# A change to a kernel

A Trainium2 kernel in raw Bass. Each change is traced through the code before it is run; then its result is given, and at the end why.

## The inputs

From the reference program:

~~~python
kernel_name = 'mk_macaron_d1_jaxref_r8_63a2c7'
_drawn_inputs = setup_inputs
def setup_inputs(seed: int=0):
    np.random.seed(seed)
    _w = jnp.asarray
    def _L0_attn_setup():
        import jax, jax.numpy as jnp
        import numpy as np
        HEADS = 16
        DIM_HEAD = 64
        key = jax.random.key(seed)
        ks = jax.random.split(key, 5)
        b, n, dim = (4, 256, 128)
        return {'x': jax.random.normal(ks[0], (b, n, dim), dtype=jnp.float32), 'Wq': jax.random.normal(ks[1], (dim, HEADS * DIM_HEAD), dtype=jnp.float32) * dim ** (-0.5), 'Wkv': jax.random.normal(ks[2], (dim, DIM_HEAD), dtype=jnp.float32) * dim ** (-0.5), 'null_kv': jax.random.normal(ks[3], (DIM_HEAD,), dtype=jnp.float32), 'Wout': jax.random.normal(ks[4], (HEADS * DIM_HEAD, dim), dtype=jnp.float32) * (HEADS * DIM_HEAD) ** (-0.5)}
    _L0_attn_in = _L0_attn_setup()
    def _L0_ffn_setup():
        import jax, jax.numpy as jnp
        import numpy as np
        N_HEADS = 16
        NUM_EXPERTS = 4
        TOP_K = 2
        D_MODEL = 128
        GATE_HID = 128
        key = jax.random.key(seed)
        ks = jax.random.split(key, 12)
        B, T, C, E = (2, 128, D_MODEL, NUM_EXPERTS)
        s = 1.0 / np.sqrt(C)
        return {'hidden_states': jax.random.normal(ks[0], (B, T, C), jnp.float32), 'Wq': jax.random.normal(ks[1], (E, C, C), jnp.float32) * s, 'bq': jnp.zeros((E, C), jnp.float32), 'Wk': jax.random.normal(ks[2], (E, C, C), jnp.float32) * s, 'bk': jnp.zeros((E, C), jnp.float32), 'Wv': jax.random.normal(ks[3], (E, C, C), jnp.float32) * s, 'bv': jnp.zeros((E, C), jnp.float32), 'Wg1': jax.random.normal(ks[4], (C, GATE_HID), jnp.float32) * s, 'bg1': jnp.zeros((GATE_HID,), jnp.float32), 'Wg2': jax.random.normal(ks[5], (GATE_HID, E), jnp.float32) / np.sqrt(GATE_HID), 'bg2': jnp.zeros((E,), jnp.float32), 'Wo': jax.random.normal(ks[6], (C, C), jnp.float32) * s, 'bo': jnp.zeros((C,), jnp.float32)}
    _L0_ffn_in = _L0_ffn_setup()
    _d = {'L0_attn_x': _L0_attn_in['x'], 'L0_attn_Wq': _L0_attn_in['Wq'], 'L0_attn_Wkv': _L0_attn_in['Wkv'], 'L0_attn_null_kv': _L0_attn_in['null_kv'], 'L0_attn_Wout': _L0_attn_in['Wout'], 'L0_ffn_Wq': _L0_ffn_in['Wq'], 'L0_ffn_bq': _L0_ffn_in['bq'], 'L0_ffn_Wk': _L0_ffn_in['Wk'], 'L0_ffn_bk': _L0_ffn_in['bk'], 'L0_ffn_Wv': _L0_ffn_in['Wv'], 'L0_ffn_bv': _L0_ffn_in['bv'], 'L0_ffn_Wg1': _L0_ffn_in['Wg1'], 'L0_ffn_bg1': _L0_ffn_in['bg1'], 'L0_ffn_Wg2': _L0_ffn_in['Wg2'], 'L0_ffn_bg2': _L0_ffn_in['bg2'], 'L0_ffn_Wo': _L0_ffn_in['Wo'], 'L0_ffn_bo': _L0_ffn_in['bo']}
    _x0 = _d['L0_attn_x']
    _d['L0_attn_x'] = jax.random.normal(jax.random.fold_in(jax.random.key(seed), 1), (2, 1024, 128), dtype=_x0.dtype)
    del _x0
    return _d
def setup_inputs(seed=0):
    import zlib
    import numpy as np
    out = dict(_drawn_inputs(seed))
    spreads = {'L0_ffn_bq': (0.0, 0.8),
     'L0_ffn_bk': (0.0, 2.0),
     'L0_ffn_bv': (0.0, 0.1),
     'L0_ffn_bg1': (0.0, 2.0),
     'L0_ffn_bg2': (0.0, 0.8),
     'L0_ffn_bo': (0.0, 0.1)}
    factors = {'L0_ffn_Wg1': 8.0}
    for name, (base, spread) in spreads.items():
        noise = np.random.default_rng([zlib.crc32(name.encode()), seed]).standard_normal(out[name].shape)
        drawn = base * np.exp(spread * noise) if base else spread * noise
        out[name] = jnp.asarray(drawn.astype(out[name].dtype))
    for name, factor in factors.items():
        out[name] = (out[name] * factor).astype(out[name].dtype)
    return out
~~~

## The kernel

This version passes the check below. Parts that the changes do not touch are left out, as marked.

~~~python
from contextlib import ExitStack
import concourse.bass as bass
from concourse import mybir
F32 = mybir.dt.float32
BF16 = mybir.dt.bfloat16
ALU = mybir.AluOpType
ACT = mybir.ActivationFunctionType
AX = mybir.AxisListType.X
P = 128
C = 128
EPS = 1e-5
def build(nc, x_in, a_wq, a_wkv, a_null, a_wout, f_wq, f_bq, f_wk, f_bk, f_wv, f_bv,
          f_wg1, f_bg1, f_wg2, f_bg2, f_wo, f_bo, out):
    B, T, _ = x_in.shape
    NT = T // P
    HALF = 512
    E = f_wq.shape[0]
    FH = 16
    FD = C // FH
    F_SCALE = float(FD) ** -0.5
    UNITS = B * FH
    NB = 4
    SHIFT = 7
    AH, AD = 16, a_wkv.shape[1]
    PAIRS = AH // 2
    A_SCALE = float(AD) ** -0.5
    KEYS = T + 1
    RING = 8
    A_LAG = 4
    MASKED = -1e30
    with ExitStack() as ctx:
        def sb(name, shape, dt=F32):
            return ctx.enter_context(nc.sbuf_tensor(name, shape, dt))
        def sem(name):
            return ctx.enter_context(nc.semaphore(name))
        q_parts_dram = nc.dram_tensor("q_parts_dram", [UNITS, 3, FD, T], BF16)
        k_parts_dram = nc.dram_tensor("k_parts_dram", [UNITS, 3, FD, T], BF16)
        o_dram = nc.dram_tensor("o_dram", [UNITS, FD, 2, 4, HALF], F32)
# ... lines 39 to 80 left out
        ARENA = 159 * 256 + 128
# ... lines 82 to 90 left out
            assert at[0] <= ARENA, at[0]
            if dt != F32:
                flat = flat.bitcast(dt)[:, 0:n]
            if len(shape) == 1:
                return flat
            names = "abcdef"[:len(shape)]
            return flat.rearrange(f"p ({' '.join(names)}) -> p {' '.join(names)}", **dict(zip(names, shape)))
        k_a = carve([B, KEYS + 1], BF16)
        k_b = carve([B, KEYS + 1], BF16)
        av = carve([B, NT, AD])
        q_part = carve([3, T], BF16)
        q_rest = carve([T])
        Q_S_AT = at[0]
        q_s = carve([2, 2, 3, T], BF16)
        a_probs = carve([RING, KEYS + 3])
        PROBS_T_AT = at[0]
        probs_T = [carve([2, 4 * (qh + 1), HALF]) for qh in range(2)]
        o_T = carve([PAIRS, T])
        at[0] = PROBS_T_AT
        kvf = carve([KEYS + 1])
        kvr = carve([KEYS + 1])
        at[0] = 0
        qkf = carve([2, T])
        qkr = carve([2, T])
        at[0] = Q_S_AT
        q_stack = carve([NB, T], BF16)
        k_stack = carve([NB, T], BF16)
        v_unit = carve([NB, NT, 32])
        parts = carve([2, 3, T], BF16)
        v_all = carve([UNITS, NT, FD])
        o_unit = carve([2, HALF])
        ytmp = carve([4, C])
        assert at[0] <= PROBS_T_AT
        at[0] = PROBS_T_AT
        probs = carve([2 * NT, HALF])
        o_all = carve([B, 2, 2, T])
        num = carve([B, T])
        den = carve([B, T])
        ps = ctx.enter_context(nc.psum_tensor("ps", [P, 8, HALF], F32))
        EXP_BANK = [0, 1, 2] * 5 + [1]
        MAX_BANK = [3, 5]
        PV_BANK = 7
        S_BANK = [3, 0]
        GATE_BANK = [6, 1]
        T_BANK = [5, 6]
        w_loaded = sem("w_loaded")
        aw_loaded = sem("aw_loaded")
        wq_loaded = [sem(f"wq_loaded_{k}") for k in range(2)]
        act_waited = sem("act_waited")
        kv_done = sem("kv_done")
        av_done = sem("av_done")
        av_ready = sem("av_ready")
        kvf_ready = sem("kvf_ready")
        kvr_ready = sem("kvr_ready")
        k_split = sem("k_split")
        k3_ready = sem("k3_ready")
        keys_ready = sem("keys_ready")
        proj_done = sem("proj_done")
        q1_ready = sem("q1_ready")
        q2_ready = sem("q2_ready")
        q3_ready = sem("q3_ready")
        pv_bank_free = sem("pv_bank_free")
        q_s_loaded = [sem(f"q_s_loaded_{k}") for k in range(2)]
        a_scores = sem("a_scores")
        a_max = sem("a_max")
        a_exp = sem("a_exp")
        a_rsum_ready = sem("a_rsum_ready")
        p0_ready = sem("p0_ready")
        a_normed = sem("a_normed")
        tr_done = [sem(f"tr_done_{k}") for k in range(2)]
        evac_dve = sem("evac_dve")
        evac_act = sem("evac_act")
        apv_done = sem("apv_done")
        p0T_done = sem("p0T_done")
        p0T_ready = sem("p0T_ready")
        null_done = sem("null_done")
        null_ready = sem("null_ready")
        ay_done = sem("ay_done")
        x_loaded = [sem(f"x_loaded_{b}") for b in range(B)]
        const_ready = sem("const_ready")
        eps_ready = sem("eps_ready")
        dve_link = sem("dve_link")
        mv_ready = sem("mv_ready")
        std_ready = sem("std_ready")
        xn_ready = sem("xn_ready")
        xT_done = sem("xT_done")
        xnT_ready = sem("xnT_ready")
        hid_done = sem("hid_done")
        hid_ready = sem("hid_ready")
        logits_done = sem("logits_done")
        gexp_in = sem("gexp_in")
        gexp_out = sem("gexp_out")
        mix_ready = sem("mix_ready")
        qk_done = sem("qk_done")
        vproj_done = sem("vproj_done")
        qkf_ready = sem("qkf_ready")
        v_ready = sem("v_ready")
        part1_ready = sem("part1_ready")
        rest_ready = sem("rest_ready")
        part2_ready = sem("part2_ready")
        part3_ready = sem("part3_ready")
        parts_stored = sem("parts_stored")
        pool_waited = sem("pool_waited")
        stacks_loaded = [sem(f"stacks_loaded_{g}") for g in range(NB)]
        rows_zeroed = sem("rows_zeroed")
        stacks_clear = sem("stacks_clear")
        v_unit_ready = sem("v_unit_ready")
        max_scores = sem("max_scores")
        max_read = sem("max_read")
        max_T_ready = sem("max_T_ready")
        max_link = sem("max_link")
        max_rows = sem("max_rows")
        scores_done = sem("scores_done")
        probs_ready = sem("probs_ready")
        pv_done = sem("pv_done")
        o_ready = sem("o_ready")
        o_stored = [sem(f"o_stored_{g}") for g in range(2)]
        o_loaded = [sem(f"o_loaded_{b}") for b in range(B)]
        den_ready = sem("den_ready")
        den_rec = sem("den_rec")
        on_ready = [sem(f"on_ready_{b}") for b in range(B)]
        y_done = sem("y_done")
        x_ready = sem("x_ready")
        out_stored = sem("out_stored")
        N_W = 14
        STEPS = [(qh, hh, 4 * qh + k) for qh in range(2) for hh in range(2) for k in range(4)]
        NS = len(STEPS)
        USES = [[(k, min(4, qt + 1 - k)) for k in range(0, qt + 1, 4)] for _, _, qt in STEPS]
        FIRST_USE = [sum(len(USES[s]) for s in range(t)) for t in range(NS)]
        V0_STEPS = (0, 1)
        Q_STEPS = (3, 5)
        V1_STEPS = (7, 8, 9, 10)
        P0_STEPS = (11, 12)
        Y_STEPS = (13, 14)
        def q_uses(pg, first, h):
            return (2 if first else 4 * pg + 1) + h
        N_USES = sum(len(v) for v in USES)
        HB = FH // NB + 1
        TB = 2 * NT
        block = ctx.enter_context(nc.Block())
        @block.sync
        def _(sp):
            for b in range(B):
                sp.dma_start(x[:, b * NT:(b + 1) * NT, :], x_in[b].rearrange("(t p) c -> p t c", p=P)).then_inc(x_loaded[b], 16)
            for k, w in enumerate((f_wq, f_wk, f_wv)):
                sp.dma_start(w_experts[:, :, k, :], w.rearrange("e c d -> c e d")).then_inc(w_loaded, 16)
            sp.dma_start(w_experts[:, :, 3, :], f_bv.unsqueeze(0).broadcast_to([P, E, C])).then_inc(w_loaded, 16)
            with nc.allow_non_contiguous_dma(reason="biases onto partitions"):
                sp.dma_start(b_experts[:, 0, :], f_bq.rearrange("e c -> c e")).then_inc(w_loaded, 16)
                sp.dma_start(b_experts[:, 1, :], f_bk.rearrange("e c -> c e")).then_inc(w_loaded, 16)
            sp.dma_start(wg1[:, :], f_wg1).then_inc(w_loaded, 16)
            sp.dma_start(wg2[:, :], f_wg2).then_inc(w_loaded, 16)
            sp.dma_start(bg1[:, :], f_bg1.unsqueeze(1)).then_inc(w_loaded, 16)
            sp.dma_start(bg2[:, :], f_bg2.unsqueeze(0).broadcast_to([P, E])).then_inc(w_loaded, 16)
            sp.dma_start(wo[:, :], f_wo).then_inc(w_loaded, 16)
            sp.dma_start(bo[:, :], f_bo.unsqueeze(0).broadcast_to([P, C])).then_inc(w_loaded, 16)
            for h in range(2):
                sp.dma_start(wkv2[:, h, :], a_wkv).then_inc(aw_loaded, 16)
                sp.dma_start(null_col[h * AD:(h + 1) * AD, :], a_null.unsqueeze(1)).then_inc(aw_loaded, 16)
            sp.dma_start(wout[:, :, :], a_wout.rearrange("(p q) c -> q p c", q=P)).then_inc(aw_loaded, 16)
            sp.sem_inc(max_rows, 16)
            def store_parts(f, b):
                for i, part_ready in enumerate((part1_ready, part2_ready, part3_ready)):
                    sp.wait_ge(part_ready, 4 * f + 4)
                    for k, dram in enumerate((q_parts_dram, k_parts_dram)):
                        sp.dma_start(dram.ap()[b * FH:(b + 1) * FH, i],
                                     parts[:, k, i, :]).then_inc(parts_stored, 16)
            def load_stacks(g, u, ul, first):
                if not first:
                    sp.wait_ge(scores_done, TB * u - TB * (NB - 1))
                qs = q_stack[0:72, g, :]
                sp.dma_start(q_stack[0:72, g, :],
                             q_parts_dram.ap()[bass.ds(ul, 1)].rearrange("u i d t -> u (i d) t").broadcast_to([3, 3 * FD, T])
                             ).then_inc(stacks_loaded[g], 16)
                for j in range(3):
                    sp.dma_start(k_stack[24 * j:24 * j + 24, g, :],
                                 k_parts_dram.ap()[bass.ds(ul, 1), j].broadcast_to([3, FD, T])).then_inc(stacks_loaded[g], 16)
            def store_o(g, u, ul):
                sp.wait_ge(o_ready, u + 1)
                for q in range(4):
                    sp.dma_start(o_dram.ap()[bass.ds(ul, 1), :, :, q, :].rearrange("u d k c -> (u d k) c"),
                                 o_unit[32 * q:32 * q + 2 * FD, g % 2, :]).then_inc(o_stored[g % 2], 16)
            def max_rows_in(g, u):
                sp.wait_ge(max_T_ready, u + 1)
                for part in range(2):
                    for blk in range(4):
                        sp.dma_start(
                            q_stack[96 + part:97 + part, g, :].rearrange("p (t b c) -> p t b c", t=NT, b=4)[:, :, blk, :],
                            max_T[32 * blk + NT * part:32 * blk + NT * part + NT, :]).then_inc(max_rows, 16)
            def ffn(ph):
                for b in range(B):
                    store_parts(ph * B + b, b)
                    sp.wait_ge(parts_stored, 96 * (B * ph + b + 1))
                    if b == 0:
                        sp.wait_ge(stacks_clear, 5 * ph + 4)
                        for g in range(NB):
                            load_stacks(g, ph * UNITS + g, g, ph == 0)
                max_rows_in(0, ph * UNITS)
                def load_o(b, u0, u1, stored):
                    for par in range(2):
                        sp.wait_ge(o_stored[par], 32 * UNITS * ph + 64 * ((stored + 1 - par) // 2))
                    sp.dma_start(o_all[(u0 - b * FH) * FD:(u1 - b * FH) * FD, b].rearrange("p k a t -> p (k a t)"),
                                 o_dram.ap()[u0:u1].rearrange("u d k q c -> (u d) (k q c)")).then_inc(o_loaded[b], 16)
                def body(ul, first, last):
                    for g in range(NB):
                        u = ph * UNITS + ul + g
                        if not (last and g == NB - 1):
                            max_rows_in((g + 1) % NB, u + 1)
                        if isinstance(ul, int) and ul == HB * NB and g == 0:
                            load_o(0, 0, FH, ul - 1)
                        if last and g == 1:
                            load_o(1, FH, UNITS - NB, ul)
                        if not (first and g == 0):
                            store_o((g - 1) % NB, u - 1, ul + g - 1)
                        if not last:
                            load_stacks(g, u + NB, ul + g + NB, False)
                body(0, True, False)
                with sp.Fori(1, HB) as i:
                    body(i * NB, False, False)
                for i in range(HB, UNITS // NB):
                    body(i * NB, False, i == UNITS // NB - 1)
                store_o(NB - 1, (ph + 1) * UNITS - 1, UNITS - 1)
                load_o(1, UNITS - NB, UNITS, UNITS)
            def load_wq(par, pg, pl):
                if not isinstance(pg, int) or pg >= 2:
                    sp.wait_ge(proj_done, 2 * pg - 2)
                sp.dma_start(wq_pair[:, par, :], a_wq[:, bass.ds(pl * 2 * AD, 2 * AD)]).then_inc(wq_loaded[par], 16)
            def build_q_s(par, pg):
                sp.wait_ge(q3_ready, 2 * pg + 2)
                if not isinstance(pg, int) or pg >= 2:
                    sp.wait_ge(a_scores, NS * pg - NS)
                for hh in range(2):
                    rows = slice(hh * AD, (hh + 1) * AD)
                    sp.dma_start(q_s[AD:P, par, hh, :, :], q_part[rows, :, :]).then_inc(q_s_loaded[par], 16)
                    sp.dma_start(q_s[0:AD, par, hh, 0:2, :], q_part[rows, 0:2, :]).then_inc(q_s_loaded[par], 16)
                    sp.dma_start(q_s[0:AD, par, hh, 2, :], q_part[rows, 0, :]).then_inc(q_s_loaded[par], 16)
            def attention():
                for k in range(2):
                    load_wq(k, k, k)
                build_q_s(0, 0)
                def body(b, pl, last):
                    for k in range(2):
                        pg = b * PAIRS + pl + k
                        if not (last and k == 1):
                            build_q_s((k + 1) % 2, pg + 1)
                        if not last:
                            nxt = pl + k + 2
                            load_wq(k, pg + 2, nxt % PAIRS if isinstance(nxt, int) else nxt)
                for b in range(B):
                    body(b, 0, False)
                    with sp.Fori(1, PAIRS // 2 - 1) as i:
                        body(b, i * 2, False)
                    body(b, PAIRS - 2, b == B - 1)
            ffn(0)
            attention()
            ffn(1)
            for b in range(B):
                sp.wait_ge(x_ready, 4 * B + 2 * b + 2)
                sp.dma_start(out[b].rearrange("(t p) c -> p t c", p=P), x[:, b * NT:(b + 1) * NT, :]).then_inc(out_stored, 16)
            sp.wait_ge(out_stored, 16 * B)
        @block.gpsimd
        def _(pool):
            nc.gpsimd.memset(ident[:, :], 1.0).then_inc(const_ready, 1)
# ... lines 354 to 361 left out
            def wait(semaphore, value):
                pool.wait_ge(semaphore, value)
                pool.sem_inc(pool_waited, 1)
# ... lines 365 to 371 left out
            def split(f):
                for c in range(4):
                    k, s = c // 2, slice((c % 2) * HALF, (c % 2 + 1) * HALF)
                    pool.wait_ge(part1_ready, 4 * f + c + 1)
                    nc.gpsimd.tensor_tensor(qkr[:, k, s], qkf[:, k, s], parts[:, k, 0, s], ALU.subtract).then_inc(rest_ready, 1)
                for c in range(4):
                    k, s = c // 2, slice((c % 2) * HALF, (c % 2 + 1) * HALF)
                    pool.wait_ge(part2_ready, 4 * f + c + 1)
                    nc.gpsimd.tensor_tensor(parts[:, k, 2, s], qkr[:, k, s], parts[:, k, 1, s], ALU.subtract).then_inc(part3_ready, 1)
            def prepare(g, u, ul, first):
                if not first:
                    wait(scores_done, TB * u - TB * (NB - 1))
                    wait(pv_done, NT // 2 * u - NT // 2 * (NB - 1))
                nc.gpsimd.memset(q_stack[96:98, g, :], 0.0).then_inc(rows_zeroed, 1)
                wait(rows_zeroed, u + 1)
                nc.gpsimd.tensor_copy(v_unit[:, g, :, 0:2 * FD:2],
                                      v_all[:, bass.ds(ul, 1), :, :].rearrange("p u k d -> p (u k) d")).then_inc(v_unit_ready, 1)
                wait(v_unit_ready, u + 1)
            def clear_stacks(ph):
                if ph:
                    pool.wait_ge(a_scores, NS * PAIRS * B)
                nc.gpsimd.memset(q_stack[:, :, :], 0.0).then_inc(stacks_clear, 1)
                nc.gpsimd.memset(k_stack[:, :, :], 0.0).then_inc(stacks_clear, 1)
                nc.gpsimd.memset(v_unit[:, :, :, :], 0.0).then_inc(stacks_clear, 1)
                pool.wait_ge(stacks_clear, 5 * ph + 3)
                nc.gpsimd.memset(k_stack[96:98, :, :], 1.0).then_inc(stacks_clear, 1)
                pool.wait_ge(stacks_clear, 5 * ph + 4)
                nc.gpsimd.memset(v_unit[:, :, :, 1:2 * FD:2], 1.0).then_inc(stacks_clear, 1)
                pool.wait_ge(stacks_clear, 5 * ph + 5)
# ... lines 401 to 417 left out
                def sums():
                    pool.wait_ge(o_loaded[0], 16 * (ph + 1))
                    for g in range(2):
                        s = slice(g * HALF, (g + 1) * HALF)
                        for kind, total in ((1, den), (0, num)):
                            nc.gpsimd.tensor_tensor(total[:, 0, s], o_all[:, 0, kind, 0, s], o_all[:, 0, kind, 1, s],
                                                    ALU.add).then_inc(den_ready, 1)
                    pool.wait_ge(den_ready, 4 * (ph + 1))
                def body(ul, last):
                    for g in range(NB):
                        if not last or g == 0:
                            prepare((g - 1) % NB, ph * UNITS + ul + g - 1 + NB, ul + g - 1 + NB, False)
                        if isinstance(ul, int) and ul == HB * NB and g == 1:
                            sums()
# ... lines 432 to 440 left out
            def q_third(pg, h):
                s = slice(h * HALF, (h + 1) * HALF)
                wait(q2_ready, 2 * pg + h + 1)
                nc.gpsimd.tensor_tensor(q_part[:, 2, s], q_rest[:, s], q_part[:, 1, s], ALU.subtract).then_inc(q3_ready, 1)
                wait(q3_ready, 2 * pg + h + 1)
            def normalize(pg, t):
                n = 1 + (STEPS[t][2] + 1) * P
                wait(a_rsum_ready, NS * pg + t + 1)
                nc.gpsimd.tensor_scalar(a_probs[:, t % RING, 1:n], a_probs[:, t % RING, 1:n], a_rsum[:, t:t + 1], 1.0,
                                        ALU.mult, ALU.mult).then_inc(a_normed, 1)
                wait(a_normed, NS * pg + t + 1)
            def attention():
                for h in range(2):
                    q_third(0, h)
                def body(pg, last):
                    for k in range(2):
                        for t in range(NS):
                            normalize(pg + k, t)
                            if t in Q_STEPS and not (last and k == 1):
                                q_third(pg + k + 1, Q_STEPS.index(t))
                with pool.Fori(0, B * PAIRS // 2 - 1) as i:
                    body(i * 2, False)
                body(B * PAIRS - 2, True)
            ffn(0)
            attention()
            ffn(1)
        @block.scalar
        def _(act):
            act.wait_ge(eps_ready, 1)
            act.sem_inc(probs_ready, TB)
            def norm_std(n, b):
                act.wait_ge(mv_ready, n + 1)
                nc.scalar.activation(rstd[:, b * NT:(b + 1) * NT], mean_var[:, b * NT:(b + 1) * NT, 1], ACT.Sqrt,
                                     bias=eps_col[:, 0:1]).then_inc(std_ready, 1)
            def norm_T(n, b, bank=0):
                for h in range(2):
                    act.wait_ge(xT_done, 2 * n + h + 1)
                    nc.scalar.activation(xnT[:, b, h * HALF:(h + 1) * HALF], ps[:, bank + h, :], ACT.Copy,
                                         accum_out=tok_sum[:, b, h:h + 1]).then_inc(xnT_ready, 1)
            def hidden(f):
                act.wait_ge(hid_done, f + 1)
                nc.scalar.activation(hid[:, :], ps[:, GATE_BANK[f % 2], 0:1].to_broadcast([P, P]), ACT.Relu, bias=bg1[:, 0:1],
                                     scale=1.0 / T).then_inc(hid_ready, 1)
            def gate_exp(f):
                act.wait_ge(gexp_in, f + 1)
                nc.scalar.activation(g_s[:, 1, :], g_s[:, 0, :], ACT.Exp).then_inc(gexp_out, 1)
            def split(f):
                for c in range(4):
                    k, s = c // 2, slice((c % 2) * HALF, (c % 2 + 1) * HALF)
                    act.wait_ge(qkf_ready, 4 * f + c + 1)
                    if f:
                        act.wait_ge(parts_stored, 96 * f)
                    nc.scalar.activation(parts[:, k, 0, s], qkf[:, k, s], ACT.Copy).then_inc(part1_ready, 1)
                for c in range(4):
                    k, s = c // 2, slice((c % 2) * HALF, (c % 2 + 1) * HALF)
                    act.wait_ge(rest_ready, 4 * f + c + 1)
                    nc.scalar.activation(parts[:, k, 1, s], qkr[:, k, s], ACT.Copy).then_inc(part2_ready, 1)
            def wait(semaphore, value):
                act.wait_ge(semaphore, value)
                act.sem_inc(act_waited, 1)
            def values_out(b):
                act.wait_ge(av_done, b + 1)
                nc.scalar.activation(av[:, b, :, :].rearrange("p t d -> p (t d)"), ps[:, 4, :], ACT.Copy).then_inc(av_ready, 1)
            def key_part(b, k):
                if k == 0:
                    act.wait_ge(kvf_ready, b + 1)
                    nc.scalar.activation(k_b[:, b, 0:KEYS], kvf[:, 0:KEYS], ACT.Copy).then_inc(k_split, 1)
                elif k == 1:
                    act.wait_ge(kvr_ready, b + 1)
                    nc.scalar.activation(k_a[:, b, 0:KEYS], kvr[:, 0:KEYS], ACT.Copy).then_inc(k_split, 1)
                else:
                    act.wait_ge(k3_ready, b + 1)
                    nc.scalar.activation(k_a[0:AD, b, 0:KEYS], kvf[0:AD, 0:KEYS], ACT.Copy).then_inc(keys_ready, 1)
            def q_first(pg, par, h):
                if h == 0 and (not isinstance(pg, int) or pg >= 1):
                    act.wait_ge(q_s_loaded[1 - par], 48 * (pg - 1 - (1 - par)) + 96)
                act.wait_ge(proj_done, 2 * pg + h + 1)
                nc.scalar.activation(q_part[:, 0, h * HALF:(h + 1) * HALF], ps[:, PV_BANK, :], ACT.Copy,
                                     scale=A_SCALE).then_inc(q1_ready, 1)
            def q_second(pg, h, k):
                act.wait_ge(pv_bank_free, k + 1)
                nc.scalar.activation(q_part[:, 1, h * HALF:(h + 1) * HALF], q_rest[:, h * HALF:(h + 1) * HALF],
                                     ACT.Copy).then_inc(q2_ready, 1)
            def a_exps(pg, t):
                qh, hh, qt = STEPS[t]
                n = 1 + (qt + 1) * P
                act.wait_ge(a_max, NS * pg + t + 1)
                if t >= RING or not isinstance(pg, int) or pg >= 1:
                    before, pair = (t - RING, pg) if t >= RING else (NS + t - RING, pg - 1)
                    use = FIRST_USE[before] + len(USES[before]) - 1
                    act.wait_ge(tr_done[use % 2], N_USES // 2 * pair + use // 2 + 1)
                nc.scalar.activation(a_probs[:, t % RING, 0:n],
                                     ps[:, S_BANK[t % 2]:S_BANK[t % 2] + (n + HALF - 1) // HALF, :].rearrange("p a b -> p (a b)")[:, 0:n],
                                     ACT.Exp, bias=a_neg_max[:, t:t + 1], accum_out=a_sum[:, t:t + 1]).then_inc(a_exp, 1)
            def a_evac(pg, t):
                qh, hh, qt = STEPS[t]
                for k, (kt, m) in enumerate(USES[t]):
                    use = FIRST_USE[t] + k
                    if use % 2 == 1:
                        act.wait_ge(tr_done[1], N_USES // 2 * pg + use // 2 + 1)
                        nc.scalar.activation(probs_T[qh][:, hh, kt:kt + m, (qt % 4) * P:(qt % 4 + 1) * P],
                                             ps[:, T_BANK[1], 0:m * P].rearrange("p (k q) -> p k q", q=P), ACT.Copy).then_inc(evac_act, 1)
            def p0_evac(b, h, bank):
                act.wait_ge(p0T_done, 2 * b + h + 1)
                if b and h == 0:
                    act.wait_ge(ay_done, 2 * b)
                nc.scalar.activation(p0_T[:, h * HALF:(h + 1) * HALF], ps[0:AH, bank, :], ACT.Copy).then_inc(p0T_ready, 1)
            def attention():
                norm_std(B, 0)
                norm_T(B, 0, 5)
                q_first(0, 0, 0)
                values_out(0)
                key_part(0, 0)
                q_second(0, 0, 0)
                q_first(0, 0, 1)
                key_part(0, 1)
                q_second(0, 1, 1)
                key_part(0, 2)
                for b in range(1, B):
                    norm_std(B + b, b)
                    norm_T(B + b, b, 5)
                    values_out(b)
                    for k in range(3):
                        key_part(b, k)
                act.wait_ge(null_done, 1)
                nc.scalar.activation(null_out[:, :], ps[0:AH, 5, 0:C], ACT.Copy).then_inc(null_ready, 1)
                def body(b, pl, switch, first, last):
                    for k in range(2):
                        pg = b * PAIRS + pl + k
                        turn = switch and k == 0
                        for t in range(NS):
                            if t >= A_LAG:
                                a_evac(pg, t - A_LAG)
                            elif not (first and k == 0):
                                a_evac(pg - 1, NS + t - A_LAG)
                            if turn and t - 1 in P0_STEPS:
                                p0_evac(b - 1, P0_STEPS.index(t - 1), PV_BANK)
                            if t - 1 in Q_STEPS and not (last and k == 1):
                                q_first(pg + 1, (k + 1) % 2, Q_STEPS.index(t - 1))
                            a_exps(pg, t)
                            if t - 1 in Q_STEPS and not (last and k == 1):
                                h = Q_STEPS.index(t - 1)
                                q_second(pg + 1, h, q_uses(pg, first and k == 0, h))
                for b in range(B):
                    body(b, 0, b > 0, b == 0, False)
                    with act.Fori(1, PAIRS // 2 - 1) as i:
                        body(b, i * 2, False, False, False)
                    body(b, PAIRS - 2, False, False, b == B - 1)
                for t in range(NS - A_LAG, NS):
                    a_evac(B * PAIRS - 1, t)
                norm_std(2 * B, 0)
                norm_T(2 * B, 0, 5)
                for h in range(2):
                    p0_evac(B - 1, h, 2 + h)
                hidden(B)
                gate_exp(B)
                split(B)
            def evacuate(g, u):
                act.wait_ge(pv_done, NT // 2 * u + NT // 2)
                act.wait_ge(o_stored[g % 2], 32 * (u - g % 2))
                nc.scalar.activation(o_unit[:, g % 2, :], ps[:, PV_BANK, :], ACT.Copy).then_inc(o_ready, 1)
            def exps(g, u, first):
                for t in range(TB):
                    act.wait_ge(scores_done, TB * u + t + 1)
                    if t % 4 == 0 and not first:
                        act.wait_ge(pv_done, NT // 2 * u - NT // 2 + t // 4 + 1)
                    nc.scalar.activation(probs[:, t, :], ps[:, EXP_BANK[t], :], ACT.Exp, scale=F_SCALE).then_inc(probs_ready, 1)
                    if t == 4 and not first:
                        evacuate((g - 1) % NB, u - 1)
            def ffn(ph):
                if ph == 0:
                    norm_std(0, 0)
                    norm_std(1, 1)
                    norm_T(0, 0)
                    hidden(0)
                    gate_exp(0)
                else:
                    norm_std(2 * B + 1, 1)
                norm_T(2 * ph * B + 1, 1)
                hidden(ph * B + 1)
                if ph == 0:
                    split(0)
                gate_exp(ph * B + 1)
                split(ph * B + 1)
                def body(ul, first):
                    for g in range(NB):
                        exps(g, ph * UNITS + ul + g, first and g == 0)
                body(0, True)
                with act.Fori(1, UNITS // NB) as i:
                    body(i * NB, False)
                evacuate(NB - 1, ph * UNITS + UNITS - 1)
            ffn(0)
            attention()
            ffn(1)
        @block.vector
        def _(dve):
            made = [0]
            def link(ins):
                made[0] += 1
                ins.then_inc(dve_link, 1)
                dve.wait_ge(dve_link, made[0])
            nc.vector.memset(eps_col[:, :], EPS).then_inc(eps_ready, 1)
            dve.sem_inc(max_read, 2)
            def norm(n, b):
                if n < B:
                    dve.wait_ge(x_loaded[b], 16)
                else:
                    dve.wait_ge(x_ready, 2 * (n - B) + 2)
                for t in range(b * NT, (b + 1) * NT):
                    ins = nc.vector.bn_stats(stats[:, t, :], x[:, t, :])
                link(ins)
                for t in range(b * NT, (b + 1) * NT):
                    ins = nc.vector.bn_aggr(mean_var[:, t, :], stats[:, t, :])
                ins.then_inc(mv_ready, 1)
                dve.wait_ge(std_ready, n + 1)
                if n:
                    dve.wait_ge(xT_done, 2 * n)
                link(nc.vector.reciprocal(rstd[:, b * NT:(b + 1) * NT], rstd[:, b * NT:(b + 1) * NT]))
                for t in range(b * NT, (b + 1) * NT):
                    ins = nc.vector.tensor_scalar(xn[:, t % NT, :], x[:, t, :], mean_var[:, t, 0:1], rstd[:, t:t + 1],
                                                  ALU.subtract, ALU.mult)
                    if t % 4 == 3:
                        ins.then_inc(xn_ready, 1)
            def gating(f, b):
                dve.wait_ge(logits_done, f + 1)
                if f == 0:
                    dve.wait_ge(w_loaded, 16 * 12)
                    dve.wait_ge(const_ready, 5)
                link(nc.vector.tensor_tensor(lg[:, :], ps[:, GATE_BANK[b], 8:8 + E], bg2[:, :], ALU.add))
                other = lg[:, :].unsqueeze(1).broadcast_to([P, E, E])
                own = lg[:, :].unsqueeze(2).broadcast_to([P, E, E])
                nc.vector.tensor_tensor(g_cmp[:, :, :], other, own, ALU.is_gt)
                link(nc.vector.tensor_tensor(g_eq[:, :, :], other, own, ALU.is_equal))
                link(nc.vector.tensor_tensor(g_eq[:, :, :], g_eq[:, :, :], tri[:, :, :], ALU.mult))
                link(nc.vector.tensor_tensor(g_cmp[:, :, :], g_cmp[:, :, :], g_eq[:, :, :], ALU.add))
                nc.vector.reduce_sum(g_s[:, 2, :], g_cmp[:, :, :], AX)
                link(nc.vector.reduce_max(g_s[:, 3, 0:1], lg[:, :], AX))
                link(nc.vector.tensor_scalar(g_s[:, 4, :], g_s[:, 2, :], 1.5, None, ALU.is_lt))
                nc.vector.tensor_scalar(g_s[:, 0, :], lg[:, :], g_s[:, 3, 0:1], None, ALU.subtract).then_inc(gexp_in, 1)
                dve.wait_ge(gexp_out, f + 1)
                link(nc.vector.tensor_tensor(g_s[:, 5, :], g_s[:, 1, :], g_s[:, 4, :], ALU.mult))
                link(nc.vector.reduce_sum(g_s[:, 6, 0:1], g_s[:, 5, :], AX))
                link(nc.vector.reciprocal(g_s[:, 7, 0:1], g_s[:, 6, 0:1]))
                link(nc.vector.tensor_scalar(gate[:, b, :], g_s[:, 5, :], g_s[:, 7, 0:1], None, ALU.mult))
                wm = w_mix[:, b].rearrange("p k d -> p (k d)")
                bm = b_mix[:, b, :]
                for e in range(E):
                    we = w_experts[:, e].rearrange("p k d -> p (k d)")
                    be = b_experts[:, :, e]
                    ge = gate[:, b, e:e + 1]
                    if e == 0:
                        nc.vector.tensor_scalar(bm, be, ge, None, ALU.mult)
                        link(nc.vector.tensor_scalar(wm, we, ge, None, ALU.mult))
                    else:
                        nc.vector.scalar_tensor_tensor(bm, be, ge, bm, ALU.mult, ALU.add)
                        ins = nc.vector.scalar_tensor_tensor(wm, we, ge, wm, ALU.mult, ALU.add)
                        if e < E - 1:
                            link(ins)
                        else:
                            ins.then_inc(mix_ready, 1)
            def project(f, b):
                dve.wait_ge(mix_ready, f + 1)
                for c in range(4):
                    k, s = c // 2, slice((c % 2) * HALF, (c % 2 + 1) * HALF)
                    dve.wait_ge(qk_done, 4 * f + c + 1)
                    if f:
                        dve.wait_ge(rest_ready, 4 * f)
# ... lines 708 to 730 left out
            def recip_0(ph, g):
                dve.wait_ge(den_ready, 4 * (ph + 1))
                s = slice(g * HALF, (g + 1) * HALF)
                nc.vector.reciprocal(den[:, 0, s], den[:, 0, s]).then_inc(den_rec, 1)
            def normalize_1(ph, g):
                dve.wait_ge(o_loaded[1], 32 * (ph + 1))
                s = slice(g * HALF, (g + 1) * HALF)
                link(nc.vector.tensor_tensor(den[:, 1, s], o_all[:, 1, 1, 0, s], o_all[:, 1, 1, 1, s], ALU.add))
                nc.vector.tensor_tensor(num[:, 1, s], o_all[:, 1, 0, 0, s], o_all[:, 1, 0, 1, s], ALU.add)
                link(nc.vector.reciprocal(den[:, 1, s], den[:, 1, s]))
                nc.vector.tensor_tensor(num[:, 1, s], num[:, 1, s], den[:, 1, s], ALU.mult).then_inc(on_ready[1], 1)
            def finish(f, b):
                for g in range(2):
                    xs = x[:, b * NT + 4 * g:b * NT + 4 * g + 4, :]
                    dve.wait_ge(y_done, 2 * f + g + 1)
                    n = f if f < B else f + B
                    if 2 * n + g:
                        dve.wait_ge(x_ready, 2 * n + g)
                    nc.vector.tensor_tensor(ytmp[:, :, :], ps[:, g, :].rearrange("p (t c) -> p t c", c=C),
                                            bo[:, :].unsqueeze(1).broadcast_to([P, 4, C]), ALU.add).then_inc(dve_link, 1)
                    made[0] += 1
                    dve.wait_ge(dve_link, made[0])
                    nc.vector.scalar_tensor_tensor(xs, ytmp[:, :, :], 0.5, xs, ALU.mult, ALU.add).then_inc(x_ready, 1)
            def keys_in(b):
                if b:
                    dve.wait_ge(keys_ready, b)
                for h in range(2):
                    dve.wait_ge(kv_done, 2 * b + h + 1)
                    ins = nc.vector.tensor_copy(kvf[:, 1 + h * HALF:1 + (h + 1) * HALF], ps[:, 2 + h, :])
                nc.vector.tensor_copy(kvf[:, 0:1], null_col[:, :]).then_inc(kvf_ready, 1)
            def keys_rest(b):
                dve.wait_ge(k_split, 2 * b + 1)
                nc.vector.tensor_tensor(kvr[:, 0:KEYS], kvf[:, 0:KEYS], k_b[:, b, 0:KEYS], ALU.subtract).then_inc(kvr_ready, 1)
                dve.wait_ge(k_split, 2 * b + 2)
                nc.vector.tensor_tensor(k_b[0:AD, b, 0:KEYS], kvr[0:AD, 0:KEYS], k_a[0:AD, b, 0:KEYS], ALU.subtract).then_inc(k3_ready, 1)
            def q_rests(pg, h):
                if h == 0 and (not isinstance(pg, int) or pg >= 1):
                    dve.wait_ge(q3_ready, 2 * pg)
                dve.wait_ge(q1_ready, 2 * pg + h + 1)
                s = slice(h * HALF, (h + 1) * HALF)
                nc.vector.scalar_tensor_tensor(q_rest[:, s], ps[:, PV_BANK, :], A_SCALE, q_part[:, 0, s], ALU.mult,
                                               ALU.subtract).then_inc(pv_bank_free, 1)
            def a_maximum(pg, t):
                n = 1 + (STEPS[t][2] + 1) * P
                dve.wait_ge(a_scores, NS * pg + t + 1)
                nc.vector.tensor_reduce(a_neg_max[:, t:t + 1],
                                        ps[:, S_BANK[t % 2]:S_BANK[t % 2] + (n + HALF - 1) // HALF, :].rearrange("p a b -> p (a b)")[:, 0:n],
                                        AX, ALU.max, negate=True).then_inc(a_max, 1)
            def a_recip(pg, b, pl, t):
                qh, hh, qt = STEPS[t]
                dve.wait_ge(a_exp, NS * pg + t + 1)
                nc.vector.reciprocal(a_rsum[:, t:t + 1], a_sum[:, t:t + 1]).then_inc(a_rsum_ready, 1)
                dve.wait_ge(a_rsum_ready, NS * pg + t + 1)
                nc.vector.tensor_tensor(p0[:, b, qt, bass.ds(2 * pl + hh, 1)], a_probs[:, t % RING, 0:1], a_rsum[:, t:t + 1],
                                        ALU.mult).then_inc(p0_ready, 1)
            def a_evac(pg, t):
                qh, hh, qt = STEPS[t]
                for k, (kt, m) in enumerate(USES[t]):
                    use = FIRST_USE[t] + k
                    if use % 2 == 0:
                        dve.wait_ge(tr_done[0], N_USES // 2 * pg + use // 2 + 1)
                        nc.vector.tensor_copy(probs_T[qh][:, hh, kt:kt + m, (qt % 4) * P:(qt % 4 + 1) * P],
                                              ps[:, T_BANK[0], 0:m * P].rearrange("p (k q) -> p k q", q=P)).then_inc(evac_dve, 1)
            def o_evac(pg, pl, qh):
                dve.wait_ge(apv_done, 2 * pg + qh + 1)
                nc.vector.tensor_scalar(o_T[:, bass.ds(pl, 1), qh * HALF:(qh + 1) * HALF].rearrange("p a b -> p (a b)"),
                                        ps[:, PV_BANK, :], 1.0, None, ALU.mult).then_inc(pv_bank_free, 1)
            def add_out(b, g, bank):
                dve.wait_ge(ay_done, 2 * b + g + 1)
                xs = x[:, b * NT + 4 * g:b * NT + 4 * g + 4, :].rearrange("p t c -> p (t c)")
                nc.vector.tensor_tensor(xs, ps[:, bank, :], xs, ALU.add).then_inc(x_ready, 1)
            def attention():
# ... lines 803 to 807 left out
                def body(b, pl, switch, first, last):
                    for k in range(2):
                        pg = b * PAIRS + pl + k
                        turn = switch and k == 0
                        before = (b - 1, PAIRS - 1) if turn else (b, pl + k - 1)
                        for t in range(NS):
                            a_maximum(pg, t)
# ... lines 815 to 822 left out
                            if t - 1 == V0_STEPS[-1] and not (first and k == 0):
                                o_evac(pg - 1, before[1], 0)
                            if t - 1 in Q_STEPS and not (last and k == 1):
                                q_rests(pg + 1, Q_STEPS.index(t - 1))
                            if t - 1 == V1_STEPS[-1] and not (first and k == 0):
                                o_evac(pg - 1, before[1], 1)
                            if turn and t - 1 in Y_STEPS:
                                add_out(b - 1, Y_STEPS.index(t - 1), PV_BANK)
                for b in range(B):
                    body(b, 0, b > 0, b == 0, False)
# ... lines 833 to 879 left out
        def _(pe):
            pe.wait_ge(const_ready, 5)
            pe.wait_ge(w_loaded, 16 * 12)
            def norm_T(n, b, bank=0):
                for h in range(2):
                    pe.wait_ge(xn_ready, 2 * n + h + 1)
                    for t in range(4):
                        ins = nc.tensor.transpose(ps[:, bank + h, t * P:(t + 1) * P], xn[:, 4 * h + t, :], ident[:, :])
                    ins.then_inc(xT_done, 1)
            def gates(n, f, b):
                pe.wait_ge(xnT_ready, 2 * n + 2)
                for h in range(2):
                    ins = nc.tensor.matmul(ps[:, GATE_BANK[b], 0:1], wg1[:, :], tok_sum[:, b, h:h + 1], start=h == 0, stop=h == 1)
                ins.then_inc(hid_done, 1)
                pe.wait_ge(hid_ready, f + 1)
                nc.tensor.matmul(ps[:, GATE_BANK[b], 8:8 + E], hid[:, :], wg2[:, :], start=True, stop=True).then_inc(logits_done, 1)
# ... lines 896 to 908 left out
            def max_tile(g, u, t):
                if t == 0:
                    pe.wait_ge(stacks_loaded[g], 64 // NB * (u - g) + 64)
                    pe.wait_ge(rows_zeroed, u + 1)
                pe.wait_ge(max_read, NT * u + t + 1)
                bank = MAX_BANK[t % 2]
                for h in range(2):
                    ins = nc.tensor.matmul(ps[:, bank + h, :], q_stack[:, g, t * P:(t + 1) * P],
                                           k_stack[:, g, h * HALF:(h + 1) * HALF], start=True, stop=True)
                ins.then_inc(max_scores, 1)
            def score_tile(g, u, kt, h):
                if kt == 0 and h == 0:
                    pe.wait_ge(max_rows, 128 * u + 128 + 16)
                t = 2 * kt + h
                bank = EXP_BANK[t]
                before = max([s for s in range(t) if EXP_BANK[s] == bank] + [max(s for s in range(TB) if EXP_BANK[s] == bank) - TB
                                                                             if t < 3 else -TB])
                pe.wait_ge(probs_ready, TB + TB * u + before + 1)
                ins = nc.tensor.matmul(ps[:, bank, :], k_stack[:, g, kt * P:(kt + 1) * P],
                                       q_stack[:, g, h * HALF:(h + 1) * HALF], start=True, stop=True)
                ins.then_inc(scores_done, 1)
            def values(g, u, j):
                if j == 0:
                    pe.wait_ge(v_unit_ready, u + 1)
                    pe.wait_ge(o_ready, u)
                pe.wait_ge(probs_ready, TB + TB * u + 4 * j + 4)
                for t in range(4 * j, 4 * j + 4):
                    col = 32 * (t % 4)
                    ins = nc.tensor.matmul(ps[col:col + 32, PV_BANK, :], v_unit[:, g, t // 2, :], probs[:, t, :],
                                           start=j == 0, stop=j == NT // 2 - 1)
                ins.then_inc(pv_done, 1)
            LAG = 2
# ... lines 941 to 954 left out
            def finish(ph, b):
                for g in range(2):
                    pe.wait_ge(on_ready[b], 2 * ph + g + 1)
                    for t in range(4):
                        ins = nc.tensor.matmul(ps[:, g, t * C:(t + 1) * C], num[:, b, (4 * g + t) * P:(4 * g + t + 1) * P],
                                               wo[:, :], start=True, stop=True)
                    ins.then_inc(y_done, 1)
# ... lines 962 to 973 left out
            def queries(pg, k, b, par, h):
                if h == 0:
                    pe.wait_ge(wq_loaded[par], 8 * (pg - par) + 16)
                if not isinstance(pg, int) or k > 0:
                    pe.wait_ge(pv_bank_free, k)
                nc.tensor.matmul(ps[:, PV_BANK, :], wq_pair[:, par, :], xnT[:, b, h * HALF:(h + 1) * HALF],
                                 start=True, stop=True).then_inc(proj_done, 1)
            def a_score_tile(pg, b, par, t):
# ... lines 982 to 998 left out
            def a_transposes(pg, t):
                qh, hh, qt = STEPS[t]
                pe.wait_ge(a_normed, NS * pg + t + 1)
                for k, (kt, m) in enumerate(USES[t]):
                    use = FIRST_USE[t] + k
                    if use >= 2 or not isinstance(pg, int) or pg >= 1:
                        pe.wait_ge(evac_act if use % 2 else evac_dve, N_USES // 2 * pg + use // 2)
                    for j in range(m):
                        ins = nc.tensor.transpose(ps[:, T_BANK[use % 2], j * P:(j + 1) * P],
                                                  a_probs[:, t % RING, 1 + (kt + j) * P:1 + (kt + j + 1) * P], ident[:, :])
                    ins.then_inc(tr_done[use % 2], 1)
            def a_values(pg, b, qh, k0, part):
# ... lines 1011 to 1017 left out
                for kt in (2 * part, 2 * part + 1):
                    q0 = max(0, kt - 4 * qh) * P
                    for hh in range(2):
                        ins = nc.tensor.matmul(ps[hh * AD:(hh + 1) * AD, PV_BANK, q0:HALF], av[:, b, kt, :],
                                               probs_T[qh][:, hh, kt, q0:HALF], start=kt == 0, stop=kt == nk - 1)
                if kt == nk - 1:
                    ins.then_inc(apv_done, 1)
            def p0_transposes(b, h, bank):
                if h == 0:
                    pe.wait_ge(p0_ready, NS * PAIRS * (b + 1))
                for t in range(4):
                    ins = nc.tensor.transpose(ps[0:AH, bank, t * P:(t + 1) * P], p0[:, b, 4 * h + t, :], ident[:, :])
                ins.then_inc(p0T_done, 1)
            def outputs(b, g, bank):
                for t in range(4):
                    tok = slice((4 * g + t) * P, (4 * g + t + 1) * P)
                    for p in range(PAIRS):
                        nc.tensor.matmul(ps[:, bank, t * C:(t + 1) * C], o_T[:, p, tok], wout[:, p, :], start=p == 0, stop=False)
                    ins = nc.tensor.matmul(ps[:, bank, t * C:(t + 1) * C], p0_T[:, tok], null_out[:, :], start=False, stop=True)
                ins.then_inc(ay_done, 1)
            def attention():
# ... lines 1039 to 1050 left out
                def body(b, pl, switch, first, last):
                    for k in range(2):
                        pg = b * PAIRS + pl + k
                        turn = switch and k == 0
                        bb = b - 1 if turn else b
                        bn = b + 1 if isinstance(pl, int) and pl + k == PAIRS - 1 else b
                        no_q = last and k == 1
                        for t in range(NS):
# ... lines 1059 to 1063 left out
                            if t in V0_STEPS and not (first and k == 0):
                                if switch and k == 1 and t == V0_STEPS[0]:
                                    pe.wait_ge(x_ready, 2 * B + 2 * b)
                                a_values(pg - 1, bb, 0, 4 * pg, V0_STEPS.index(t))
                            if t in Q_STEPS and not no_q:
                                h = Q_STEPS.index(t)
                                queries(pg + 1, q_uses(pg, first and k == 0, h), bn, (k + 1) % 2, h)
                            if t in V1_STEPS and not (first and k == 0):
                                a_values(pg - 1, bb, 1, 4 * pg + (1 if no_q else 3), V1_STEPS.index(t))
                            if turn and t in P0_STEPS:
                                h = P0_STEPS.index(t)
                                if h == 0:
                                    pe.wait_ge(pv_bank_free, 4 * pg + 4)
                                else:
                                    pe.wait_ge(p0T_ready, 2 * (b - 1) + 1)
                                p0_transposes(b - 1, h, PV_BANK)
                            if turn and t in Y_STEPS:
                                g = Y_STEPS.index(t)
                                if g == 0:
                                    pe.wait_ge(p0T_ready, 2 * b)
                                else:
                                    pe.wait_ge(x_ready, 2 * B + 2 * b - 1)
                                outputs(b - 1, g, PV_BANK)
                for b in range(B):
                    body(b, 0, b > 0, b == 0, False)
# ... lines 1089 to 1143 left out
_INS = ["L0_attn_x", "L0_attn_Wq", "L0_attn_Wkv", "L0_attn_null_kv", "L0_attn_Wout", "L0_ffn_Wq", "L0_ffn_bq", "L0_ffn_Wk",
        "L0_ffn_bk", "L0_ffn_Wv", "L0_ffn_bv", "L0_ffn_Wg1", "L0_ffn_bg1", "L0_ffn_Wg2", "L0_ffn_bg2", "L0_ffn_Wo", "L0_ffn_bo"]
def kernel(**inputs):
# ... lines 1147 to 1152 left out
    for name in _INS:
        a = _np.ascontiguousarray(inputs[name])
        arrays[f"in_{name}"] = a
        args.append(nc.dram_tensor(f"in_{name}", a.shape, _mybir.dt.from_np(a.dtype), kind="ExternalInput").ap())
    x_shape = inputs["L0_attn_x"].shape
    args.append(nc.dram_tensor("out_0", x_shape, _mybir.dt.float32, kind="ExternalOutput").ap())
# ... lines 1159 to 1162 left out
~~~

## The check

Each version is built for the chip and then run in the instruction-level simulator with its race detector on. The run must end, and the outputs must be finite and agree with the reference within bounds. A version can fail by a data race, a semaphore race, a deadlock, NaN or inf, wrong values, a read of memory that it has not written, or a refusal by the build. The simulator fills memory that was never written with NaN and refuses most reads of bytes that still belong to an earlier tile. The race detector takes semaphore waits and drains, with what follows from them, as order. Queue order serves between TensorE's matmuls and transposes, except in the row-tile case below; on another engine it does not order a compute instruction's write after an earlier compute instruction's read, whatever the distance. It also counts as data races, when nothing orders them, two engines on one PSUM bank and 32-partition quadrant, reads included; two matmuls from different row tiles of one tiling mode into one bank and quadrant; and two Pool instructions in which different Q7 cores both read or both write the same 16 partitions, the cores being counted from each operand's start partition. A wait on an engine's compute instruction covers its earlier compute instructions. Most reads of SBUF or PSUM bytes last written under another tensor's name are refused, padding included.

## Change 1, to the kernel above

~~~diff
--- before.py
+++ after.py
@@ -218,9 +218,9 @@
         USES = [[(k, min(4, qt + 1 - k)) for k in range(0, qt + 1, 4)] for _, _, qt in STEPS]
         FIRST_USE = [sum(len(USES[s]) for s in range(t)) for t in range(NS)]
         V0_STEPS = (0, 1)
-        Q_STEPS = (3, 5)
-        V1_STEPS = (7, 8, 9, 10)
-        P0_STEPS = (11, 12)
+        Q_STEPS = (3, 6)
+        V1_STEPS = (8, 9, 10, 11)
+        P0_STEPS = (12, 13)
         Y_STEPS = (13, 14)
         def q_uses(pg, first, h):
             return (2 if first else 4 * pg + 1) + h
~~~

### Trace

1. The diff in order.
- `Q_STEPS` (3, 5) → (3, 6): the second query half moves one step later on PE, ACT, DVE and Pool (PSUM bank 7, `q_part`, `q_rest`, `proj_done`, `q1_ready`, `q2_ready`, `q3_ready`, `pv_bank_free`).
- `V1_STEPS` (7..10) → (8..11): the `a_values` of qh=1 and the second `o_evac` move (bank 7, `probs_T[1]`, `o_T`).
- `P0_STEPS` (11, 12) → (12, 13): `p0_transposes` on PE and `p0_evac` on ACT move (bank 7, `p0_T`, `p0T_done`, `p0T_ready`).
- `Y_STEPS` stays (13, 14), so step 13 is now in both tuples.

2. Q at 6: do the counts on bank 7 still match? For pg ≥ 1, the last pair apart, the DVE increments of `pv_bank_free` come as `o_evac` 0 (t=2), `q_rests` h0 (t=4), h1 (t=7), `o_evac` 1 (t=12). That is the old order. `q_uses` gives 4*pg+1 and 4*pg+2, and V1 passes 4*pg+3 as `k0`. The order and the constants agree.

3. Q at 6: can it stall? PE issues h1 at t=6. ACT at t=7 runs `q_first`, then `a_exps(pg, 7)`, then `q_second`, which waits `pv_bank_free` from DVE's `q_rests` at t=7. Before that, DVE needs `a_maximum(7)`, fed by score tile 7. Pool runs `q_third` after `normalize(pg, 6)`, and its `q2_ready` comes from that ACT step. PE's first V1 visit is t=8, where the `k0` count 4*pg+3 is met by DVE t=7. Score tile 7 belongs to PE step 7, earlier than that visit. The printed lines show no circle here.

4. V1 at 8..11: does a read of `probs_T[1]` meet the next pair's overwrite? `STEPS[8]` is the first with qh=1. ACT writes its part in `a_evac(pg, t - A_LAG)` at t=12, after `tr_done[1]`. If PE transposes step 8 at its own t=12, the last `a_values` at t=11 is earlier in PE's order, and a wait on a later PE instruction covers it. The position of `a_transposes` lies in left-out lines 1059 to 1063 of PE's `body`, so this closes if that lag of four holds. A lag of three would put the step 8 transposes ahead of the V1 matmuls in step 11.

5. P0 and Y on PE, turn pair: B=2, so b=1, pl=0, k=0, pg=8.
- t=12, h=0: `pe.wait_ge(pv_bank_free, 4 * pg + 4)` asks 36. DVE's `o_evac` at its t=12 supplies it after the last `a_values`. Then four transposes raise `p0T_done` to 1.
- t=13, h=1: `pe.wait_ge(p0T_ready, 2 * (b - 1) + 1)` asks 1. ACT at t=13 (t-1=12) runs `p0_evac(0, 0, 7)`. The second transposes then raise `p0T_done` to 2.
- Same t=13, g=0: `pe.wait_ge(p0T_ready, 2 * b)` asks 2. PE stands here until ACT completes `p0_evac(0, 1, 7)`.

6. When does ACT reach that evacuation? It runs when `t - 1` is 13, so at ACT t=14. But that iteration begins with `a_evac(pg, t - A_LAG)`, which is `a_evac(8, 10)`. Uses: steps 0 to 7 have one each, and steps 8 to 15 two each, so FIRST_USE[10] = 12 and its uses are 12 and 13. Use 13 is odd, so ACT executes `act.wait_ge(tr_done[1], N_USES // 2 * pg + use // 2 + 1)`: 12*8 + 6 + 1 = 103. Only `a_transposes(8, 10)` provides that 103rd increment.

7. Where does PE issue `a_transposes(8, 10)`? The call sits in left-out lines 1059 to 1063, at the head of the step. Five lines fit a score tile plus the four-line `if t >= A_LAG` / `elif` seen in ACT's body, which would put step 10's transposes at PE t=14. PE is held at t=13. In that case PE waits for ACT's `p0T_ready`, ACT waits for PE's `tr_done[1]`, and neither moves.

8. Was the old spacing free of this? With P0 at 12, ACT ran h=1 at its t=13, after `a_evac(8, 9)`. Under the same lag those transposes are at the head of PE t=13, before the wait. The change removes just that one step of slack. Could another producer break the circle? `p0T_ready` is raised only in `p0_evac`, so none can.

9. Y on DVE: `add_out` at t=14 and 15 follows `ay_done`, which PE never reaches here.

10. Weighing. The circular wait between PE step 13 and ACT step 14 is met on every schedule if the PE lag equals `A_LAG`, which the printed ACT loop strongly suggests. A lag of three would instead reopen the question of `probs_T[1]` in step 4. The forecast is a hang at the first batch switch.

Verdict before the run: it deadlocks (chance of passing: 4 in 100).

### Result

The version deadlocked.

~~~text
DeadlockException: Deadlock detected!
simulate(): machine quiescent with 54 timeline(s) still parked — deadlock:
  core 0 I-12266: parked on SemWait { wait: SyncWait { sync_type: semaphore, id: 132, ant_name: Some("p0T_ready"), wait_mode: sem_ge_imm, wait_value: Some(2), wait_reg: None }, receive_overhead_ns: 29 }
  core 0 I-1898: parked on SemWait { wait: SyncWait { sync_type: semaphore, id: 123, ant_name: Some("a_rsum_ready"), wait_mode: sem_ge_reg, wait_value: None, wait_reg: Some("Pool_tmp_1895") }, receive_overhead_ns: 8 }
  core 0 I-3899: parked on SemWait { wait: SyncWait { sync_type: semaphore, id: 127, ant_name: Some("tr_done_1"), wait_mode: sem_ge_imm, wait_value: Some(103), wait_reg: None }, receive_overhead_ns: 8 }
[cut]
~~~

## Trying a fix

Steps 5 to 7 found it: I-12266 waits `p0T_ready` for 2, I-3899 `tr_done_1` for 103; Pool's `a_rsum_ready` wait follows, likely. The rest is cut. Here `Y_STEPS` is moved to trail `P0_STEPS`; at (14, 15), DVE's `t - 1` test would miss 15, so both `add_out` calls go there.

~~~diff
--- before.py
+++ after.py
@@ -222,5 +222,5 @@
         V1_STEPS = (8, 9, 10, 11)
         P0_STEPS = (12, 13)
-        Y_STEPS = (13, 14)
+        Y_STEPS = (14, 15)
         def q_uses(pg, first, h):
             return (2 if first else 4 * pg + 1) + h
@@ -827,6 +827,7 @@
                             if t - 1 == V1_STEPS[-1] and not (first and k == 0):
                                 o_evac(pg - 1, before[1], 1)
-                            if turn and t - 1 in Y_STEPS:
-                                add_out(b - 1, Y_STEPS.index(t - 1), PV_BANK)
+                            if turn and t == Y_STEPS[-1]:
+                                for g in range(2):
+                                    add_out(b - 1, g, PV_BANK)
                 for b in range(B):
                     body(b, 0, b > 0, b == 0, False)
~~~

PE reaches step 14's head before it waits for `p0T_ready` 2, so ACT can likely get count 103. At step 15 DVE frees bank 7 for the second `outputs`, then adds it, raising `x_ready` to 5 and 6 before the next pair's `V0_STEPS` wait. The new risk is DVE standing inside step 15: a left-out PE wait on later DVE work would hang. The printed order makes that unlikely, and the counts stay unchanged. Chance of passing: 89 in 100.

The patched version passed the check.

The pass confirms that `Y_STEPS` behind `P0_STEPS` removes the hang, and that both `add_out` calls fit DVE step 15; neither hunk was tested alone. It does not measure the margin there, and the patched version was not run on a chip. It cures the fault and keeps all three moved tuples. It gives up the one-step distance between the second `outputs` and its `add_out`. The order inside PE's step was a guess at left-out lines.

## Why change 1 failed

The rule comes from the code: each engine runs its list in order, so a wait blocks everything behind it. Before the change `P0_STEPS` ended at 12 and `Y_STEPS` began at 13, so PE issued the transposes that ACT evacuates first in its step before it waited for that step's `p0_evac`. A chip would hang as well (not run): the code's semaphore waits form the circle.

The trace in hindsight. The forecast was right. Step 6 decided it with the value 103, and step 7 closed the circle; both recount correctly, and so do the asks of 36, 1 and 2 in step 5. Steps 3, 4, 7 and 8 rested on left-out lines: the place of the score tiles, and of `a_transposes` within a PE step. The result settles the latter as far as the hang needs: a lag of three would have issued step 10's transposes at the head of t=13, before the wait, so the alternative in steps 4 and 10 does not arise. The patched version keeps the V1 steps at 8 to 11, and its pass shows no overwrite of `probs_T[1]` there. Step 8 correctly names the old protection, one step between P0 and Y.

To carry over. When step tuples of a software pipeline are moved, check each wait whose distance from its producer has changed, above all where two phases now share a step: find the engine step that raises the awaited semaphore, and what that engine waits for before it gets there.
